# A change to a kernel

A Trainium2 kernel in raw Bass. Each change is traced through the code before it is run; then its result is given, and at the end why.

## The inputs

The reference program's inputs, by name, type and shape:

~~~text
x: float32 [64, 64, 128]
ctx_1024: float32 [64, 64, 128]
mask_BxSx1_ff1: float32 [64, 64, 1]
mask_BxSx1024_bf0: bool [64, 64, 128]
mask_Bx1xSxS2_if1: int32 [64, 1, 64, 64]
mask_Bx1xSxS2_ik0: int32 [64, 1, 64, 64]
L0_xattn_content_bias: float32 [16, 64]
L0_xattn_position_bias: float32 [16, 64]
L0_xattn_Wq: float32 [128, 1024]
L0_xattn_Wk: float32 [128, 1024]
L0_xattn_Wv: float32 [128, 1024]
L0_xattn_Wr: float32 [128, 1024]
L0_xattn_Wo: float32 [1024, 128]
L0_xattn_ln1_g: float32 [128]
L0_xattn_ln1_b: float32 [128]
L0_xattn_W1: float32 [128, 512]
L0_xattn_b1: float32 [512]
L0_xattn_W2: float32 [512, 128]
L0_xattn_b2: float32 [128]
L0_xattn_ln2_g: float32 [128]
L0_xattn_ln2_b: float32 [128]
L1_xattn_msa_Wv: float32 [8, 8]
L1_xattn_msa_Wk: float32 [8, 8]
L1_xattn_msa_Wq: float32 [8, 8]
L1_xattn_msa_Wo: float32 [128, 128]
L1_xattn_msa_bo: float32 [128]
L1_xattn_ca_Wv: float32 [8, 8]
L1_xattn_ca_Wk: float32 [8, 8]
L1_xattn_ca_Wq: float32 [8, 8]
L1_xattn_ca_Wo: float32 [128, 128]
L1_xattn_ca_bo: float32 [128]
L1_xattn_ff_W1: float32 [512, 128]
L1_xattn_ff_b1: float32 [512]
L1_xattn_ff_W2: float32 [128, 512]
L1_xattn_ff_b2: float32 [128]
L1_xattn_ln1_g: float32 [128]
L1_xattn_ln1_b: float32 [128]
L1_xattn_ln2_g: float32 [128]
L1_xattn_ln2_b: float32 [128]
L1_xattn_ln3_g: float32 [128]
L1_xattn_ln3_b: float32 [128]
L2_xattn_Wt: float32 [128, 128]
L2_xattn_bt: float32 [128]
L2_xattn_Wv: float32 [128, 128]
L2_xattn_bv: float32 [128]
L2_xattn_Wg: float32 [128, 256]
L2_xattn_bg: float32 [128]
L2_xattn_gamma: float32 [128]
L2_xattn_beta: float32 [128]
L3_xattn_sa_ln_g: float32 [128]
L3_xattn_sa_ln_b: float32 [128]
L3_xattn_sa_in_w: float32 [384, 128]
L3_xattn_sa_in_b: float32 [384]
L3_xattn_sa_out_w: float32 [128, 128]
L3_xattn_sa_out_b: float32 [128]
L3_xattn_ca_q_ln_g: float32 [128]
L3_xattn_ca_q_ln_b: float32 [128]
L3_xattn_ca_kv_ln_g: float32 [128]
L3_xattn_ca_kv_ln_b: float32 [128]
L3_xattn_ca_in_w: float32 [384, 128]
L3_xattn_ca_in_b: float32 [384]
L3_xattn_ca_out_w: float32 [128, 128]
L3_xattn_ca_out_b: float32 [128]
L3_xattn_moe_ln_g: float32 [128]
L3_xattn_moe_ln_b: float32 [128]
L3_xattn_router_w: float32 [8, 128]
L3_xattn_router_b: float32 [8]
L3_xattn_e_fc1_w: float32 [8, 512, 128]
L3_xattn_e_fc1_b: float32 [8, 512]
L3_xattn_e_fc2_w: float32 [8, 128, 512]
L3_xattn_e_fc2_b: float32 [8, 128]
~~~

## The kernel

This version passes the check below. Parts that the changes do not touch are left out, as marked.

~~~python
from contextlib import ExitStack
import numpy as np
import concourse.bass as bass
from concourse import mybir
F32 = mybir.dt.float32
F32R = mybir.dt.float32r
BF16 = mybir.dt.bfloat16
U8 = mybir.dt.uint8
I32 = mybir.dt.int32
U32 = mybir.dt.uint32
ALU = mybir.AluOpType
ACT = mybir.ActivationFunctionType
AX = mybir.AxisListType
P = 128
S = 64
D = 128
H = 16
# ... lines 18 to 21 left out
FC = FF // P
# ... lines 23 to 37 left out
def wait(e, sem, value):
    if not (isinstance(value, int) and value <= 0):
        e.wait_ge(sem, value)
def wait_alone(e, sem, value):
    wait(e, sem, value)
    e.nop(nofuse=True)
def opening(k):
    return isinstance(k, int) and k == -1
# ... lines 46 to 65 left out
def build(nc, a, out, phases=None):
# ... lines 67 to 70 left out
    with ctx:
# ... lines 72 to 74 left out
        def sem(name):
            if name not in sems:
                sems[name] = ctx.enter_context(nc.semaphore("is_" + name))
            return sems[name]
        PS = ctx.enter_context(nc.psum_tensor("PS", [P, 8, 512], F32))
# ... lines 80 to 97 left out
        no_weights = zeros[:, 0:1].unsqueeze(2).to_broadcast([P, 1, FF])
# ... lines 99 to 124 left out
        def carve(shape, start=None):
            if start is not None:
                taken[0] = start
            n = int(np.prod(shape))
            v = work[:, taken[0]:taken[0] + n]
            taken[0] += n
            assert taken[0] <= WORK, taken[0]
            if len(shape) == 2:
                v = v.rearrange("p (a b) -> p a b", a=shape[0])
            elif len(shape) == 3:
                v = v.rearrange("p (a b c) -> p a b c", a=shape[0], b=shape[1])
            elif len(shape) == 4:
                v = v.rearrange("p (a b c d) -> p a b c d", a=shape[0], b=shape[1], c=shape[2])
            return v
        loads = [(cols[:, :], a["cols"]), (rows[:, :, :], a["rows"].partition_broadcast(P)),
                 (ident[:, :], a["ident"]), (token_mask[:, :], a["token_mask"]),
                 (w_l0ff1[:, :], a["l0_W1"]), (w_l0ff2[:, :, :], a["l0_W2"]),
                 (w_l1ff1[:, :], a["l1_W1"]), (w_l1ff2[:, :, :], a["l1_W2"]),
                 (w_l2[:, :, :], a["l2_W"]), (w_router[:, :], a["router"]), (w_eb2[:, :], a["e_b2"]),
                 (X[:, :, :], a["x"].rearrange("(t b) s d -> (b s) t d", b=2))]
        loads += [(w_att[n][:, :, :], a["w_" + n]) for n in w_att]
        loads += [(w_out[n][:, :, :], a["wo_" + n]) for n in w_out]
        def meet(e, phase):
            e.drain().then_inc(sem("phase_done"), 1)
            e.wait_ge(sem("phase_done"), 5 * (phase + 1))
        def moments_vector(e, kind, count, source, stats, moments, tiles):
            wait_alone(e, sem(kind + "_moments_kept"), count - 1)
            for t in range(tiles):
                ins = e.bn_stats(stats[:, t], source(t))
            ins.then_inc(sem(kind + "_stats"), 1)
            wait_alone(e, sem(kind + "_stats"), count)
            for t in range(tiles):
                ins = e.bn_aggr(moments[:, t], stats[:, t])
            ins.then_inc(sem(kind + "_moments"), 1)
        def inv_std_pool(e, kind, count, moments, var_eps, mean, inv_std, t0, tiles):
            wait_alone(e, sem(kind + "_moments"), count)
            e.tensor_scalar(var_eps[:, 0:tiles], moments[:, 0:tiles, 1], EPS, None, ALU.add)\
                .then_inc(sem(kind + "_var_eps"), 1)
            e.tensor_tensor(mean[:, bass.ds(t0, tiles)], moments[:, 0:tiles, 0], zeros[:, 0:tiles], ALU.add)
            wait_alone(e, sem(kind + "_var_eps"), count)
            e.tensor_tensor(inv_std[:, bass.ds(t0, tiles)], var_eps[:, 0:tiles], half_power[:, 0:tiles], ALU.pow)\
                .then_inc(sem(kind + "_moments_kept"), 1)
        def x_moments_vector(e, kind, count, t0, tiles):
            moments_vector(e, kind, count, lambda t: X[:, bass.ds(t0 + t, 1)].rearrange("p a d -> p (a d)"),
                           next_stats, next_moments, tiles)
        def x_inv_std_pool(e, kind, count, t0, tiles):
            inv_std_pool(e, kind, count, next_moments, next_var_eps, tile_mean, tile_inv_std, t0, tiles)
        QK, QR, VO = (tables[:, i] for i in range(3))
        wqT = carve((H, P), 0)[0:DK]
        wkT = carve((H, P))[0:DK]
        wvT = carve((H, P))[0:DK]
        wo0 = carve((H, P))[0:DK]
        wr = carve((H, DK))
        peT = carve((KL,))
        rT = carve((H, KL))[0:DK]
        cbT = carve((H,))[0:DK]
        pbT = carve((H,))[0:DK]
        pb_wide = carve((H, P))[0:DK]
        key_bias = sb("key_bias", [P, H])
        l0_loads = [(wqT, a["l0_WqT"]), (wkT, a["l0_WkT"]), (wvT, a["l0_WvT"]), (wo0, a["l0_Wo"]),
                    (wr, a["l0_Wr"]), (peT, a["peT"]), (cbT, a["l0_cb"]), (pbT, a["l0_pb"])]
        kv_tok = carve((2, 2, D), 0)
        kvT = carve((2, 2, 2, S))
        qkT = carve((2, H, S))
        rel_sb = carve((H, KL + 1))
        rel_shifted = carve((2, 8, KL))
        probs = probs_area[:, :].rearrange("p (u b h k) -> p u b h k", u=2, b=2, h=8)
        probsT = carve((2, 8 * P))
        pkvT = carve((H, P))
        row_max = carve((2, 2, 8))
        neg_max = carve((2, 2, 8))
        row_sum = carve((2, 2, 8))
        row_inv = carve((2, 2, 8))
        mask8 = ctx.enter_context(nc.sbuf_tensor("mask8", [S, 2, 2, KL], U8))
        mask_bias = ctx.enter_context(nc.sbuf_tensor("mask_bias", [S, 2, 2, KL], BF16))
        scratch = nc.dram_tensor("rel_scratch", [2, H, S * (KL + 1)], F32, kind="Internal").ap()
        SCALE0 = float(DK) ** -0.5
        ctx_in, x_in = a["ctx"], a["x"]
        def use_head(m):
            return m if isinstance(m, int) and m < 2 else 9 * m
        def use_rel(m, g):
# ... lines 206 to 211 stand in the diff
            for dst, src in loads:
                e.dma_start(dst, src).then_inc(sem("params_loaded"), 16)
            e.wait_ge(sem("params_loaded"), 16 * len(loads))
            for dst, src in ((w_e1[:, :, :], a["e_W1"]), (w_e2[:, :, :, :], a["e_W2"])):
                e.dma_start(dst, src).then_inc(sem("experts_loaded"), 16)
            meet(e, 0)
            def load_tokens(k, u, m):
                wait_alone(e, sem("l0_context_done"), 8 * (m - 1))
                wait_alone(e, sem("l0_mask_ready"), m - 1)
                e.dma_start(kv_tok[0:S, u], ctx_in[bass.ds(2 * m, 2)].rearrange("b s d -> s b d"))\
                    .then_inc(sem(f"l0_kv_loaded{u}"), 16)
                e.dma_start(kv_tok[S:P, u], x_in[bass.ds(2 * m, 2)].rearrange("b s d -> s b d"))\
                    .then_inc(sem(f"l0_kv_loaded{u}"), 16)
# ... lines 225 to 231 stand in the diff
                        .then_inc(sem("l0_rel_written"), 16)
                wait_alone(e, sem("l0_rel_written"), 32 * m + 32)
                wait_alone(e, sem("l0_rows_done"), 4 * m)
                for hh in range(2):
                    src = scratch[:, :, S:S + S * KL].rearrange("b (n two) (q k) -> two q (b n) k", two=2, q=S)
                    e.dma_start(rel_shifted[S * hh:S * hh + S].rearrange("p b n k -> p (b n) k"), src[hh])\
                        .then_inc(sem("l0_rel_read"), 16)
            def step(k, u, head, front, back):
                n = 2 * k + u
                if head and opening(k):
                    load_tokens(k, u, n + 2)
                if front:
                    shift_relative(n + 1)
                if head and not opening(k):
                    load_tokens(k, u, n + 2)
            walk(e, NT, step)
        def l0_pool(e, c):
            e.memset(half_power[:, :], -0.5)
            e.memset(zeros[:, :], 0.0).then_inc(sem("no_weights"), 1)
            e.wait_ge(sem("params_loaded"), 16 * len(loads))
            for i in range(2):
                e.tensor_copy(twice[:, S * i:S * i + S], ident[0:S, 0:S])
            meet(e, 0)
            e.memset(rel_sb[:, :, 0:1], 0.0).then_inc(sem("l0_rel_pad"), 1)
            def step(k, u, head, front, back):
                if head:
                    m = 2 * k + u + 2
                    e.wait_ge(sem(f"l0_mask_loaded{u}"), 16 * (k + 2))
                    wait_alone(e, sem("l0_rows_done"), 4 * (m - 1))
                    e.tensor_scalar(mask_bias[:, u], mask8[:, u], MASKED, None, ALU.mult)\
                        .then_inc(sem("l0_mask_ready"), 1)
                if back:
                    n = 2 * k + u
                    x_inv_std_pool(e, "l0", n + 1, n, 1)
            walk(e, NT, step)
        def l0_tensor(e, c):
            e.wait_ge(sem("l0_weights_loaded"), 16 * len(l0_loads))
            used = [0]
            def bank():
                n = used[0]
                used[0] += 1
                wait(e, sem("l0_table_drained"), n - 1)
                return PS[:, n % 2]
            e.wait_ge(sem("l0_pb_wide"), 1)
            for q in range(4):
                o = bank()
                for i in range(4):
                    h = 4 * q + i
                    ins = e.matmul(o[0:DK, i * KL:(i + 1) * KL], wr[:, h], peT, start=True, stop=True)
                ins.then_inc(sem("l0_table_done"), 1)
            o = bank()
            for h in range(H):
                ins = e.matmul(o[:, h:h + 1], wkT[:, h], cbT[:, h:h + 1], start=True, stop=True)
            ins.then_inc(sem("l0_table_done"), 1)
            e.wait_ge(sem("l0_table_drained"), 4)
            for left, right in ((wqT, wkT), (wvT, wo0), (wqT, rT), (pb_wide, rT)):
                for q in range(4):
                    o = bank()
                    for i in range(4):
                        h = 4 * q + i
                        ins = e.matmul(o[:, i * P:(i + 1) * P], left[:, h], right[:, h], start=True, stop=True)
                    ins.then_inc(sem("l0_table_done"), 1)
            meet(e, 0)
            def step(k, u, head, front, back):
                n = 2 * k + u
                m, v = n + 1, 1 - u
                if opening(k):
# ... lines 299 to 307 stand in the diff
                    if j == 0:
                        wait(e, sem("l0_context_drained"), 8 * n)
                    elif j == 1:
                        wait(e, sem("l0_out_added"), n)
                    else:
                        wait(e, sem("l0_context_drained"), 8 * n + j - 1)
                    return PS[:, 2 + (u + j) % 2]
                def transpose_probs(b):
                    e.wait_ge(sem("l0_probs_ready"), 2 * n + b + 1)
                    for g in range(2):
                        o = drained(2 * b + g)
                        for i in range(4):
                            ins = e.transpose(o[:, i * P:i * P + P], probs[:, u, b, 4 * g + i], ident[:, :])
# ... lines 321 to 327 stand in the diff
                        ins.then_inc(sem("l0_projected"), 1)
                if back:
# ... lines 330 to 336 stand in the diff
                        o = PS[:, 4 + g]
                        wait(e, sem("l0_rows_done"), 4 * (m - 1) + g + 1)
                        e.matmul(o.rearrange("p (i k) -> p i k", i=4), twice[:, :],
                                 mask_bias[:, v, b].unsqueeze(1).to_broadcast([S, 4, KL]),
                                 start=True, stop=False, skip_group_check=True)
                        for i in range(4):
                            h = 8 * (g % 2) + 2 * i
                            ins = e.matmul(o[:, i * KL:i * KL + KL], qkT[:, b, h:h + 2],
                                           kvT[:, v, :, b], start=False, stop=(i == 3), skip_group_check=True)
                        ins.then_inc(sem("l0_scores_done"), 1)
                if back:
                    for g in range(2):
                        for b in range(2):
                            o = drained(4 + 2 * g + b)
                            e.wait_ge(sem("l0_context_drained"), 8 * n + 2 * b + g + 1)
                            e.matmul(o, kv_tok[:, u, b], probsT[:, b, 512 * g:512 * g + 512], start=True, stop=True)\
                                .then_inc(sem("l0_context_done"), 1)
                    o = drained(8)
# ... lines 355 to 367 stand in the diff
            walk(e, NT, step)
        def l0_vector(e, c):
            e.wait_ge(sem("l0_weights_loaded"), 16 * len(l0_loads))
            e.tensor_copy(pb_wide, pbT.unsqueeze(2).to_broadcast([DK, H, P])).then_inc(sem("l0_pb_wide"), 1)
            n = 0
            for q in range(4):
                e.wait_ge(sem("l0_table_done"), n + 1)
                e.tensor_copy(rT[:, 4 * q:4 * q + 4], PS[0:DK, n % 2].rearrange("p (i k) -> p i k", i=4))\
                    .then_inc(sem("l0_table_drained"), 1)
                n += 1
            e.wait_ge(sem("l0_table_done"), n + 1)
            e.tensor_copy(key_bias[:, :], PS[:, n % 2, 0:H]).then_inc(sem("l0_table_drained"), 1)
            n += 1
            for table in (QK, VO, QR, rel_bias):
                for q in range(4):
                    e.wait_ge(sem("l0_table_done"), n + 1)
                    e.tensor_copy(table[:, 4 * q:4 * q + 4], PS[:, n % 2].rearrange("p (i k) -> p i k", i=4))\
                        .then_inc(sem("l0_table_drained"), 1)
                    n += 1
            meet(e, 0)
            e.wait_ge(sem("l0_rel_pad"), 1)
            def keep_kvT(m, u):
# ... lines 390 to 396 stand in the diff
                shift = 0 if opening(k) else u
                if opening(k):
                    keep_kvT(n + 2, u)
                def normalise(b):
                    e.wait_ge(sem("l0_exp_done"), 2 * n + b + 1)
                    e.reciprocal(row_inv[:, u, b], row_sum[:, u, b]).then_inc(sem("l0_inv_ready"), 1)
                    e.wait_ge(sem("l0_inv_ready"), 2 * n + b + 1)
                    e.tensor_tensor(probs[:, u, b], probs[:, u, b],
                                    row_inv[:, u, b].unsqueeze(2).to_broadcast([P, 8, KL]), ALU.mult)\
                        .then_inc(sem("l0_probs_ready"), 1)
# ... lines 407 to 433 stand in the diff
                        b = g // 2
                        wait_alone(e, sem("l0_scores_done"), 4 * m + g + 1)
                        for i in range(4):
                            hp = 4 * (g % 2) + i
                            ins = e.tensor_tensor_reduce(probs[:, v, b, hp], PS[:, 4 + g, i * KL:i * KL + KL],
                                                         rel_shifted[:, b, hp], 1.0, LOWEST, ALU.add, ALU.max,
                                                         row_max[:, v, b, hp:hp + 1])
                        ins.then_inc(sem("l0_rows_done"), 1)
                        if g % 2:
# ... lines 443 to 454 stand in the diff
            walk(e, NT, step)
        def l0_scalar(e, c):
# ... lines 457 to 462 stand in the diff
                            j = 2 * b + g
                            e.wait_ge(sem("l0_context_done"), 8 * n + j + 1)
                            if j == 0:
                                wait(e, sem("l0_context_done"), 8 * n)
                            e.activation(probsT[:, b, 512 * g:512 * g + 512], PS[:, 2 + (u + j) % 2], ACT.Copy)\
                                .then_inc(sem("l0_context_drained"), 1)
                    wait(e, sem("l0_out_done"), n)
                    for g in range(2):
                        for b in range(2):
                            j = 4 + 2 * g + b
                            e.wait_ge(sem("l0_context_done"), 8 * n + j + 1)
                            e.activation(pkvT[:, 8 * g:8 * g + 8, S * b:S * b + S],
                                         PS[:, 2 + (u + j) % 2].rearrange("p (h q) -> p h q", h=8), ACT.Copy)\
                                .then_inc(sem("l0_context_drained"), 1)
                if front:
                    m, v = n + 1, 1 - u
                    for b in range(2):
                        e.wait_ge(sem("l0_max_ready"), 2 * m + b + 1)
                        for hp in range(8):
                            ins = e.activation(probs[:, v, b, hp], probs[:, v, b, hp], ACT.Exp,
                                               bias=neg_max[:, v, b, hp:hp + 1], scale=SCALE0,
                                               accum_out=row_sum[:, v, b, hp:hp + 1])
                        ins.then_inc(sem("l0_exp_done"), 1)
            walk(e, NT, step)
        y_tok = carve((2, D), 0)
        c_tok = carve((2, D))
        c_norm = carve((2, D))
        norm_a = carve((D,))
        norm_b = carve((D,))
        yT = carve((2, P))
        cT = carve((2, P))
        q_sb = carve((2, P))
        k_sb = carve((2, P))
        q_masked = carve((2, 2, 4, S))
        k_masked = carve((2, 2, 4, S))
        v_ones = sb("v_ones", [P, 2, 2, H, HD + 1])
        att_probs = carve((2, 2, 8, S))
        att_max = carve((2, 2, 8))
        att_probsT = carve((2, 4, P))
        den_inv = carve((2, 8))
        att_ctx = carve((2, 8, HD))
        att_ctxT = carve((2, 2, S))[0:S]
        mask_int = ctx.enter_context(nc.sbuf_tensor("mask_int", [S, 2, 2, S], I32))
        att_mask = ctx.enter_context(nc.sbuf_tensor("att_mask", [S, 2, 2, S], BF16))
        SCALE1, SCALE3 = float(D) ** -0.5, float(HD) ** -0.5
        ATT = [
            dict(name="msa", i=0, g="ln02_g", b="ln02_b", token_mask=True, mask="mask1", mi=0, cross=None,
                 bias="msa_bo", scale=SCALE1),
            dict(name="ca1", i=1, g="ln11_g", b="ln11_b", token_mask=False, mask="mask2", mi=1, cross=0,
                 bias="ca1_bo", scale=SCALE1),
            dict(name="sa", i=2, pre=("sa_g", "sa_b"), mask=None, cross=None, bias="sa_bo", scale=SCALE3,
                 qkb=("sa_bq", "sa_bk"), vb="sa_bv"),
            dict(name="ca", i=3, pre=("caq_g", "caq_b"), mask=None, cross=1, cnorm=("cakv_g", "cakv_b"),
                 bias="ca_bo", scale=SCALE3, qkb=("ca_bq", "ca_bk"), vb="ca_bv"),
        ]
        def tile(t):
            return X[:, bass.ds(t, 1)].rearrange("p a d -> p (a d)")
        def att_sync(e, c):
            cross, masked = c["cross"], c["mask"]
            def step(k, u, head, front, back, late=False):
                m = 2 * k + u + 2
                if head and cross is not None:
                    if "cnorm" in c:
                        wait_alone(e, sem("att_c_normed"), m - 1)
                    else:
                        wait_alone(e, sem("att_transposed"), c["i"] * NT + m - 1)
                        wait_alone(e, sem("ctx_moments"), m - 1)
                    e.dma_start(c_tok[:, u], ctx_in[bass.ds(2 * m, 2)].rearrange("b s d -> (b s) d"))\
                        .then_inc(sem(f"att_c_loaded{u}"), 16)
                if head and masked:
                    wait_alone(e, sem("att_mask_ready"), c["mi"] * NT + m - 1)
                    e.dma_start(mask_int[:, u], a[masked][bass.ds(2 * m, 2)].rearrange("b s k -> s b k"))\
                        .then_inc(sem(f"att_mask_loaded{u}"), 16)
            walk(e, NT, step)
        def att_pool(e, c):
            base = c["i"] * NT
            cross = c["cross"]
            def step(k, u, head, front, back, late=False):
                n = base + 2 * k + u
                if front:
# ... lines 543 to 545 left out
                    e.tensor_tensor(k_masked[:, v], k_sb[:, v].rearrange("p (b k) -> p b k", b=2).unsqueeze(2)
                                    .to_broadcast([P, 2, 4, S]),
                                    col("place").unsqueeze(1).unsqueeze(3).to_broadcast([P, 2, 4, S]), ALU.mult)\
                        .then_inc(sem("att_k_masked"), 1)
                if head:
# ... lines 551 to 559 left out
                    e.tensor_tensor(xn, xn if "pre" in c else y_tok[:, u], row(c["bias"]), ALU.add)\
# ... lines 561 to 567 left out
        def att_tensor(e, c):
# ... lines 569 to 572 left out
            def step(k, u, head, front, back, late=False):
# ... lines 574 to 606 left out
                if front:
# ... lines 608 to 611 left out
                    for b in range(2):
                        wait(e, sem("att_shifted"), 2 * m + b - 1)
                        o = PS[:, 2 + b]
                        if c["mask"]:
                            e.matmul(o.rearrange("p (i k) -> p i k", i=8), twice[:, :],
                                     att_mask[:, v, b].unsqueeze(1).to_broadcast([S, 8, S]),
# ... lines 618 to 647 left out
        def att_vector(e, c):
# ... lines 649 to 658 left out
            def mask_queries(m, v):
                e.wait_ge(sem("att_qk_kept"), m + 1)
                wait(e, sem("att_scores_done"), 2 * (m - 1))
                e.tensor_tensor(q_masked[:, v], q_sb[:, v].rearrange("p (b q) -> p b q", b=2).unsqueeze(2)
                                .to_broadcast([P, 2, 4, S]),
                                col("group").unsqueeze(1).unsqueeze(3).to_broadcast([P, 2, 4, S]), ALU.mult)\
                    .then_inc(sem("att_q_masked"), 1)
            def step(k, u, head, front, back, late=False):
                n = base + 2 * k + u
                if head:
# ... lines 669 to 682 left out
                    else:
# ... lines 684 to 690 left out
                        ins = e.scalar_tensor_tensor(to, norm_a, tile_inv_std[:, at], row(c["b"]), ALU.mult, ALU.add)
# ... lines 692 to 696 left out
                if front:
# ... lines 698 to 700 left out
                    if cross == 0:
                        moments_vector(e, "ctx", m - base + 1, lambda t: c_tok[:, v], c_stats, c_moments, 1)
                        e.tensor_reduce(pooled[:, bass.ds(2 * (m - base), 2)],
                                        cT[:, v].rearrange("p (b s) -> p b s", b=2), AX.X, ALU.add)
                    e.wait_ge(sem("att_projected"), m + 1)
                    wait(e, sem("att_pv_done"), m - 1)
                    for half in range(2):
# ... lines 708 to 710 left out
                        if "vb" in c:
                            for b in range(2):
                                vb = row(c["vb"])[r].rearrange("p (h two w) -> p h two w", two=2, w=HD)[:, :, half]
                                ins = e.tensor_tensor(to[:, 8 * b:8 * b + 8], of[:, 8 * b:8 * b + 8], vb, ALU.add)
# ... lines 715 to 717 left out
                if late:
                    e.wait_ge(sem("att_out_done"), n)
                    e.wait_ge(sem("att_base_ready"), n)
                    e.tensor_tensor(tile(n - base - 1), tile(n - base - 1), PS[:, 7, 2 * P:3 * P], ALU.add)\
# ... lines 722 to 724 left out
                if front:
                    m = n + 1
                    for b in range(2):
# ... lines 728 to 731 left out
                        e.tensor_tensor(att_probs[:, v, b], s3, att_max[:, v, b].unsqueeze(2)
                                        .to_broadcast([P, 8, S]), ALU.subtract).then_inc(sem("att_shifted"), 1)
                if back:
# ... lines 735 to 739 left out
                    e.tensor_tensor(att_ctx, pv[:, :, :, 0:HD], den_inv.unsqueeze(3).to_broadcast([P, 2, 8, HD]),
                                    ALU.mult).then_inc(sem("att_ctx_ready"), 1)
            walk_late(e, NT, step)
        def att_scalar(e, c):
            base = c["i"] * NT
            cross = c["cross"]
            def step(k, u, head, front, back, late=False):
                n = base + 2 * k + u
                if front:
# ... lines 749 to 752 left out
                    for i, (to, of) in enumerate(((q_sb, PS[:, 1, 0:P]), (k_sb, PS[:, 1, P:2 * P]))):
                        if "qkb" in c:
                            ins = e.activation(to[:, v], of, ACT.Identity, bias=col(c["qkb"][i]))
# ... lines 756 to 770 left out
                if head:
# ... lines 772 to 775 left out
                    for i, (to, of, gb) in enumerate(((yT, PS[:, 0, 0:P], c.get("pre")),
                                                      (cT, PS[:, 0, P:2 * P], c.get("cnorm")))[:1 if cross is None else 2]):
                        if gb:
                            ins = e.activation(to[:, u], of, ACT.Identity, bias=col(gb[1]), scale=col(gb[0]))
# ... lines 780 to 796 left out
        def quad_norm_vector(e, base, k, u, gb, masked, done_before):
# ... lines 798 to 816 left out
            for t in range(QT):
                ins = e.scalar_tensor_tensor(qn_b[:, t] if masked else q_tok[:, u, t], qn_a[:, t],
                                             inv(t), row(gb[1]), ALU.mult, ALU.add)
            if masked:
                ins.then_inc(sem("quad_shifted"), 1)
                e.wait_ge(sem("quad_shifted"), m + 1)
                ins = e.tensor_tensor(q_tok[:, u], qn_b, token_mask[:, bass.ds(QT * (m - base), QT)].unsqueeze(2)
                                      .to_broadcast([P, QT, D]), ALU.mult)
# ... lines 825 to 832 left out
        def quad_keep_scalar(e, base, k, u, gb=None, split=True):
            m = base + 2 * k + u + 2
            e.wait_ge(sem("quad_transposed"), m + 1)
            if gb:
                ins = e.activation(qT[:, u], PS[:, 0], ACT.Identity, bias=col(gb[1]), scale=col(gb[0]))
            else:
                ins = e.activation(qT[:, u], PS[:, 0], ACT.Copy)
            if split:
                if gb:
                    ins = e.activation(qT_hi[:, u], PS[:, 0], ACT.Identity, bias=col(gb[1]), scale=col(gb[0]))
# ... lines 843 to 857 left out
        def ff_pool(e, c):
# ... lines 859 to 862 left out
            def step(k, u, head, front, back):
                if head:
                    m = 2 * k + u + 2
                    e.wait_ge(sem("quad_normed"), c["q"] * NQ + m + 1)
                    e.tensor_tensor(tiles(m), q_tok[:, u], row(c["b2"]).unsqueeze(1).to_broadcast([P, QT, D]), ALU.add)\
                        .then_inc(sem("ff_base_ready"), 1)
                    quad_split_pool(e, c["q"] * NQ, c["i"] * NQ, k, u)
                if back:
                    n = 2 * k + u
                    x_inv_std_pool(e, "ff", c["i"] * NQ + n + 1, QT * n, QT)
                    if c["i"] == 0:
                        w, hi, lo = (x[:, bass.ds(n, 1)] for x in (w_e1, *w_e1_parts))
                        wait(e, sem("experts_loaded"), 32)
                        e.tensor_tensor(hi, w, no_weights, ALU.add).then_inc(sem("expert_rounded"), 1)
# ... lines 877 to 902 left out
        def ff_vector(e, c):
            base = c["q"] * NQ
            def step(k, u, head, front, back):
# ... lines 906 to 908 left out
                if back:
# ... lines 910 to 912 left out
                    e.tensor_tensor(xs, xs, PS[:, 5 + u].rearrange("p (t d) -> p t d", t=QT), ALU.add)\
# ... lines 914 to 917 left out
        def ff_scalar(e, c):
            e.activation(w_ff1_parts[c["i"]][0][:, :], c["w1"][:, :], ACT.Copy).then_inc(sem("ff_rounded"), 1)
            def step(k, u, head, front, back):
# ... lines 921 to 924 left out
                if front:
                    m, v = n + 1, 1 - u
                    wait(e, sem("ff_out_done"), m - 1)
                    for f in range(FC):
                        e.wait_ge(sem("ff_h_done"), FC * m + f + 1)
                        e.activation(ff_h[:, v, f], PS[:, 1 + f], ACT.Relu, bias=col(c["b1"])[:, f:f + 1])\
# ... lines 931 to 956 left out
        over_tokens = lambda x: x.unsqueeze(2).to_broadcast([P, NBU, S])
        def l2_pool(e, c):
            e.wait_ge(sem("l2_vis_kept"), 2)
            def step(k, u, head, front, back, late):
# ... lines 961 to 967 left out
                if late:
                    wait_alone(e, sem("l2_f_moments"), n)
                    e.tensor_scalar(f_var_eps, f_moments[:, :, 1], EPS, None, ALU.add).then_inc(sem("l2_f_var_eps"), 1)
# ... lines 971 to 977 left out
                if back:
                    e.wait_ge(sem("l2_gated"), n + 1)
                    e.wait_ge(sem("l2_feat_kept"), n + 1)
                    e.tensor_tensor(by_batch(fused[:, u]), by_batch(fused[:, u]), gated, ALU.add)\
# ... lines 982 to 1014 left out
        def l2_vector(e, c):
# ... lines 1016 to 1018 left out
            def step(k, u, head, front, back, late):
# ... lines 1020 to 1027 left out
                if back:
                    e.wait_ge(sem("l2_exp_done"), n + 1)
                    wait(e, sem("l2_inv_ready"), n)
                    e.tensor_reduce(l2_sum, routes[:, u], AX.X, ALU.add).then_inc(sem("l2_sum_ready"), 1)
# ... lines 1032 to 1056 left out
                if back:
# ... lines 1058 to 1063 left out
                    e.tensor_tensor(gate, gate, by_batch(PS[:, 3 + 3 * u]), ALU.add).then_inc(sem("l2_gate_summed"), 1)
# ... lines 1065 to 1073 left out
                if late:
                    e.wait_ge(sem("l2_f_scaled"), n)
                    e.wait_ge(sem("l2_f_inv_std"), n)
                    for t in range(QT):
                        ins = e.scalar_tensor_tensor(X[:, bass.ds(QT * (n - 1) + t, 1)].rearrange("p a d -> p (a d)"),
                                                     f_scaled[:, t], f_inv_std[:, t:t + 1], row("l2_b"),
                                                     ALU.mult, ALU.add)
                    ins.then_inc(sem("l2_out_ready"), 1)
                if back:
# ... lines 1083 to 1085 left out
                    e.scalar_tensor_tensor(gated, gate, 1.0, wv, ALU.add, ALU.mult).then_inc(sem("l2_gated"), 1)
# ... lines 1087 to 1092 left out
        def l2_scalar(e, c):
            e.wait_ge(sem("l2_vis_done"), 1)
            e.activation(vis, PS[:, 5, 0:NB], ACT.Identity, bias=col("bv"), scale=1.0 / S).then_inc(sem("l2_vis_kept"), 1)
# ... lines 1096 to 1098 left out
            def step(k, u, head, front, back, late):
                n = 2 * k + u
                m, v = n + 1, 1 - u
                if front:
# ... lines 1103 to 1105 left out
                    e.activation(tp[:, v], PS[:, 1], ACT.Identity, bias=col("bt")).then_inc(sem("l2_tp_ready"), 1)
                    wait(e, sem("l2_f_transposed"), m - 1)
                    e.activation(fused[:, v], qT[:, v], ACT.Copy).then_inc(sem("l2_feat_kept"), 1)
                if back:
                    e.wait_ge(sem("l2_gate_summed"), n + 1)
                    e.activation(gate, gate, ACT.Tanh, scale=0.5, bias=half_bg).then_inc(sem("l2_gate_tanh"), 1)
# ... lines 1112 to 1185 left out
        def moe_vector(e, c):
            def step(k, u, head, front, back):
                n = 2 * k + u
                m, v = n + 1, 1 - u
                if front:
                    misc = row("misc")
                    each = lambda x: x.unsqueeze(2).to_broadcast([P, QT, NE])
                    e.wait_ge(sem("moe_logits_done"), m + 1)
                    e.tensor_tensor(logits, PS[:, 1, 0:QT * NE].rearrange("p (t x) -> p t x", t=QT),
                                    misc[:, 0:NE].unsqueeze(1).to_broadcast([P, QT, NE]), ALU.add)\
# ... lines 1196 to 1208 left out
                    e.tensor_scalar(gap_den, gap_exp, 1.0, None, ALU.add).then_inc(sem("moe_den_ready"), 1)
                    e.wait_ge(sem("moe_at_f_ready"), m + 1)
                    for i in range(2):
                        ins = e.tensor_tensor(hit[:, i], misc[:, NE:2 * NE].unsqueeze(1).to_broadcast([P, QT, NE]),
# ... lines 1213 to 1224 left out
                    e.tensor_tensor(mix[:, v], hit[:, 0], hit[:, 1], ALU.add).then_inc(sem("moe_mix_ready"), 1)
                for x in range(NE):
                    if back:
# ... lines 1228 to 1232 left out
                        for t in range(QT):
                            xt = X[:, bass.ds(QT * n + t, 1)].rearrange("p a d -> p (a d)")
                            ins = e.scalar_tensor_tensor(xt, PS[:, 6 + x % 2, D * t:D * t + D], mix[:, u, t, x:x + 1], xt,
                                                         ALU.mult, ALU.add)
                        ins.then_inc(sem("moe_added"), 1)
                    if front and x == 3:
                        e.wait_ge(sem("moe_biases_done"), m + 1)
                        e.tensor_tensor(tiles(m), tiles(m), PS[:, 1].rearrange("p (t d) -> p t d", t=QT), ALU.add)\
# ... lines 1241 to 1244 left out
        def moe_scalar(e, c):
            def step(k, u, head, front, back):
# ... lines 1247 to 1252 left out
                for x in range(NE):
                    if back:
                        if x:
                            wait(e, sem("moe_down_done"), n * NE + x - 1)
                        for f in range(FC):
                            e.wait_ge(sem("moe_h_done"), (n * NE + x) * FC + f + 1)
                            e.activation(e_h[:, x % 2, f], PS[:, 2 + f], ACT.Gelu,
                                         bias=col("e_b1")[:, FC * x + f:FC * x + f + 1]).then_inc(sem("moe_h_ready"), 1)
# ... lines 1261 to 1400 left out
~~~

## The check

Each version is built for the chip and then run in the instruction-level simulator with its race detector on. The run must end, and the outputs must be finite and agree with the reference within bounds. A version can fail by a data race, a semaphore race, a deadlock, NaN or inf, wrong values, a read of memory that it has not written, or a refusal by the build. The simulator fills memory that was never written with NaN and refuses most reads of bytes that still belong to an earlier tile.

## Change 1, to the kernel above

~~~diff
--- before.py
+++ after.py
@@ -206,6 +206,10 @@
             return 2 + g if isinstance(m, int) and m == 0 else 9 * m + 1 + g
         def use_qk(m, g):
             return use_rel(m, g) + 4
+        def kept_head(m):
+            return m if isinstance(m, int) and m < 2 else 5 * m
+        def kept_rel(m, g):
+            return 2 + g if isinstance(m, int) and m == 0 else 5 * m + 1 + g
         def l0_sync(e, c):
             for i, (dst, src) in enumerate(l0_loads):
                 e.dma_start(dst, src).then_inc(sem("l0_weights_loaded"), 16)
@@ -225,7 +229,7 @@
                 e.dma_start(mask8[:, u], a["mask0"][bass.ds(2 * m, 2)].rearrange("b s k -> s b k"))\
                     .then_inc(sem(f"l0_mask_loaded{u}"), 16)
             def shift_relative(m):
-                wait_alone(e, sem("l0_projections_drained"), use_rel(m, 3) + 1)
+                wait_alone(e, sem("l0_rel_kept"), kept_rel(m, 3) + 1)
                 wait_alone(e, sem("l0_rel_read"), 32 * m)
                 for b in range(2):
                     e.dma_start(scratch[b].rearrange("h (q c) -> q h c", q=S), rel_sb[S * b:S * b + S])\
@@ -299,9 +303,14 @@
                     transpose_kv(k, u, n + 2)
                 shift = 0 if opening(k) else u
                 if front:
-                    e.wait_ge(sem("l0_projections_drained"), use_head(m) + 1)
+                    e.wait_ge(sem("l0_rel_kept"), kept_head(m) + 1)
                     for g in range(4):
-                        wait(e, sem("l0_projections_drained"), use_rel(m, g) - 1)
+                        if g == 0:
+                            wait(e, sem("l0_qk_kept"), 4 * m)
+                        elif g > 1:
+                            wait(e, sem("l0_rel_kept"), kept_rel(m, g - 2) + 1)
+                        elif opening(k):
+                            e.wait_ge(sem("l0_rel_kept"), 2)
                         e.matmul(PS[:, (shift + g) % 2], kvT[:, v, 1], QR[:, 4 * g:4 * g + 4],
                                  start=True, stop=True).then_inc(sem("l0_projected"), 1)
                 def drained(j):
@@ -321,7 +330,10 @@
                         ins.then_inc(sem("l0_context_done"), 1)
                 if front:
                     for g in range(4):
-                        wait(e, sem("l0_projections_drained"), use_qk(m, g) - 1)
+                        if g < 2:
+                            wait(e, sem("l0_rel_kept"), kept_rel(m, g + 2) + 1)
+                        else:
+                            wait(e, sem("l0_qk_kept"), 4 * m + g - 1)
                         for i in range(4):
                             ins = e.matmul(PS[:, (shift + g) % 2, i * P:i * P + P], QK[:, 4 * g + i],
                                            kvT[:, v, 1], start=True, stop=True)
@@ -330,7 +342,7 @@
                     transpose_probs(0)
                     transpose_probs(1)
                 if front:
-                    e.wait_ge(sem("l0_projections_drained"), use_qk(m, 3) + 1)
+                    e.wait_ge(sem("l0_qk_kept"), 4 * m + 4)
                     e.wait_ge(sem("l0_mask_ready"), m + 1)
                     for g in range(4):
                         b = g // 2
@@ -355,13 +367,13 @@
                     for h in range(H):
                         if h % 8 == 0:
                             e.wait_ge(sem("l0_context_drained"), 8 * n + 6 + h // 4)
+                        if h == 12 and head:
+                            transpose_kv(k, u, n + 2)
                         ins = e.matmul(o[:, 0:D], pkvT[:, h], VO[:, h], start=(h == 0), stop=(h == H - 1))
                     ins.then_inc(sem("l0_out_done"), 1)
-                if head and not opening(k):
-                    transpose_kv(k, u, n + 2)
             def transpose_kv(k, u, m):
                 e.wait_ge(sem(f"l0_kv_loaded{u}"), 32 * (k + 2))
-                wait(e, sem("l0_projections_drained"), use_head(m) - 1)
+                wait(e, sem("l0_qk_kept"), 4 * (m - 1) + 3)
                 for b in range(2):
                     ins = e.transpose(PS[:, u, b * P:b * P + P], kv_tok[:, u, b], ident[:, :])
                 ins.then_inc(sem("l0_projected"), 1)
@@ -390,7 +402,7 @@
                 e.wait_ge(sem("l0_projected"), use_head(m) + 1)
                 wait(e, sem("l0_scores_done"), 4 * (m - 1))
                 e.tensor_copy(kvT[:, u], PS[:, u, 0:2 * KL].rearrange("p (b a k) -> p a b k", b=2, a=2))\
-                    .then_inc(sem("l0_projections_drained"), 1)
+                    .then_inc(sem("l0_rel_kept"), 1)
             def step(k, u, head, front, back):
                 n = 2 * k + u
                 m, v = n + 1, 1 - u
@@ -407,27 +419,14 @@
                 if front:
                     wait(e, sem("l0_rel_written"), 32 * m)
                     for g in range(4):
-                        if g == 2 and back:
-                            normalise(0)
                         e.wait_ge(sem("l0_projected"), use_rel(m, g) + 1)
                         e.tensor_tensor(rel_sb[:, 4 * g:4 * g + 4, 1:KL + 1],
                                         PS[:, (shift + g) % 2].rearrange("p (i k) -> p i k", i=4),
                                         rel_bias[:, 4 * g:4 * g + 4], ALU.add)\
-                            .then_inc(sem("l0_projections_drained"), 1)
-                if back and not front:
+                            .then_inc(sem("l0_rel_kept"), 1)
+                if back:
                     normalise(0)
                     normalise(1)
-                if front:
-                    wait(e, sem("l0_scores_done"), 4 * m)
-                    for g in range(4):
-                        if g == 2 and back:
-                            normalise(1)
-                        e.wait_ge(sem("l0_projected"), use_qk(m, g) + 1)
-                        e.tensor_tensor(qkT[:, :, 4 * g:4 * g + 4].rearrange("p b i q -> p i b q"),
-                                        PS[:, (shift + g) % 2].rearrange("p (i b q) -> p i b q", i=4, b=2),
-                                        key_bias[:, 4 * g:4 * g + 4].unsqueeze(2).unsqueeze(3)
-                                        .to_broadcast([P, 4, 2, S]), ALU.add)\
-                            .then_inc(sem("l0_projections_drained"), 1)
                 if front:
                     e.wait_ge(sem("l0_rel_read"), 32 * m + 32)
                     for g in range(4):
@@ -443,12 +442,12 @@
                             e.wait_ge(sem("l0_rows_done"), 4 * m + g + 1)
                             e.tensor_scalar(neg_max[:, v, b], row_max[:, v, b], -SCALE0, None, ALU.mult)\
                                 .then_inc(sem("l0_max_ready"), 1)
+                if head and not opening(k):
+                    keep_kvT(n + 2, u)
                 if back:
                     e.wait_ge(sem("l0_out_done"), n + 1)
                     xn = X[:, bass.ds(n, 1)].rearrange("p a d -> p (a d)")
                     e.tensor_tensor(xn, xn, PS[:, 2 + u, 0:D], ALU.add).then_inc(sem("l0_out_added"), 1)
-                if head and not opening(k):
-                    keep_kvT(n + 2, u)
                 if back:
                     wait_alone(e, sem("l0_out_added"), n + 1)
                     x_moments_vector(e, "l0", n + 1, n, 1)
@@ -457,6 +456,18 @@
             meet(e, 0)
             def step(k, u, head, front, back):
                 n = 2 * k + u
+                if front:
+                    m = n + 1
+                    shift = 0 if opening(k) else u
+                    wait(e, sem("l0_scores_done"), 4 * m)
+                    for g in range(4):
+                        e.wait_ge(sem("l0_projected"), use_qk(m, g) + 1)
+                        for i in range(4):
+                            h = 4 * g + i
+                            ins = e.activation(qkT[:, :, h], PS[:, (shift + g) % 2, i * P:i * P + P]
+                                               .rearrange("p (b q) -> p b q", b=2), ACT.Identity,
+                                               bias=key_bias[:, h:h + 1])
+                        ins.then_inc(sem("l0_qk_kept"), 1)
                 if back:
                     for b in range(2):
                         for g in range(2):
~~~

### Trace

1. Hunks in order.
 - `kept_head`, `kept_rel`: new counts of period 5 (one kvT copy plus four rel adds per tile).
 - `l0_sync.shift_relative`: waits on `l0_rel_kept` instead of `l0_projections_drained`.
 - `l0_tensor` front, rel matmuls: waits per g on `l0_qk_kept` or `l0_rel_kept`; PS banks 0 and 1.
 - `l0_tensor` front, qk matmuls: the same two semaphores, same banks.
 - Scores: waits `l0_qk_kept` at `4 * m + 4`.
 - Out matmuls: the non-opening `transpose_kv` moves inside the loop at `h == 12`; the wait inside `transpose_kv` becomes `l0_qk_kept` at `4 * (m - 1) + 3`.
 - `keep_kvT`: increments `l0_rel_kept`.
 - `l0_vector` front: qk drains removed, `normalise` regrouped, rel adds increment `l0_rel_kept`; `keep_kvT` goes ahead of the `out_added` add.
 - `l0_scalar` front: new qk drain from PS into `qkT` with `key_bias`, incrementing `l0_qk_kept`.

2. Which tile each step handles. `n = 2 * k + u`; head serves n+2, front n+1, back n. With k = -1, `opening(k)` is true: u=0 gives n=-2 and head m=0; u=1 gives n=-1, head m=1 and front m=0. The body of `walk` is left out, but the passing counts fix the order: `use_head(m)` is m for m below 2 and `use_rel(0, g)` is `2 + g`. So heads 0 and 1 both come before rel of tile 0 in `l0_projected`. From k=0: n=0 has front 1, head 2, back 0.

3. New counts on `l0_rel_kept`. Vector order: kvT 0 (index 0), kvT 1 (index 1), rel of tile 0 (2 to 5), then at n=0 rel of tile 1 (6 to 9) and kvT 2 (10). `kept_rel(1, 0)` is 5+1 = 6 and `kept_head(2)` is 10. A middle trip m=2: rel 11 to 14, kvT 3 at 15 = 5*3. The formulas agree, and one engine makes all the increments.

4. Rel bank reuse. Opening, shift 0: g=0 uses bank 0, whose kvT 0 was copied (`kept_head(0) + 1` = 1). g=1 uses bank 1, where head 1 was transposed; `elif opening(k): e.wait_ge(sem("l0_rel_kept"), 2)` covers it. At n=0, u=0, m=1: g=0 waits `l0_qk_kept` 4, so both banks' qk readers of tile 0 are finished. g=2 waits `kept_rel(1, 0) + 1` = 7, the reader of g=0. At n=1, u=1, m=2: shift 1, g=1 lands in bank 0 where head 2 sat, and `kept_head(2) + 1` = 11 was waited for.

5. Qk bank reuse. g=0 and g=1 wait for rel g=2 and g=3 through `kept_rel(m, g + 2) + 1`. g=2 waits `4 * m + 1`, the drain of qk g=0 in the same bank; g=3 waits `4 * m + 2`. These hold.

6. `transpose_kv`, steady state. At n=0, u=0, m=2: `wait(e, sem("l0_qk_kept"), 4 * (m - 1) + 3)` asks for 7. Qk of tile 1 uses banks 0, 1, 0, 1, so bank 0's last reader is g=2, the seventh drain. The bound is exact, and those matmuls were issued earlier in the step. The o bank there is 2+u, so the `first_mm` bit clearing stays away from the open out accumulation, as the Trainium skill's PSUM page limits it to one bank.

7. `transpose_kv`, opening. Question: does the same formula hold for m=0 and m=1, when no qk tile precedes them? For m=0 the value is 4*(-1)+3 = -1, and `if not (isinstance(value, int) and value <= 0)` drops the wait. For m=1 the value is 4*0+3 = 3, so a real wait for three increments of `l0_qk_kept` is emitted.

8. Who can supply those three? Only `ins.then_inc(sem("l0_qk_kept"), 1)` in `l0_scalar`, inside `if front`. The first such drain belongs to m=0 and waits `e.wait_ge(sem("l0_projected"), use_qk(m, g) + 1)`; `use_qk(0, 0)` = 2+0+4 = 6, so it needs 7.

9. What `l0_projected` can reach first. The tensor queue does transpose 0 (count 1), then at u=1 meets `transpose_kv(k, u, n + 2)` with m=1. In the diff that call stands before `shift = 0 if opening(k) else u` and before the `if front:` rel and qk matmuls. The count stays at 1 until the wait passes. Rel and qk of tile 0 are behind it on the same queue, and the Trainium skill's architecture page gives each engine its own instruction stream, so the later matmuls cannot overtake a semaphore wait in that stream.

10. Test for escape. The replaced wait was `use_head(m) - 1`, which for m=1 is 0 and was skipped; for m=0, -1. The old expression carried the opening case, the new one does not. m is a plain int here, because `opening` requires an int k. Other waits of form m-1 with nothing added, such as `4 * (m - 1)` in `keep_kvT`, give 0 at m=1. Nothing preloads `l0_qk_kept` in printed lines, and the new name appears only in the changed hunks. The cycle is closed: tensor needs 3 scalar drains, scalar needs 7 projections, tensor has issued 1.

11. Remaining places. `qkT` in scalar waits `l0_scores_done` at 4m, so the preceding tile's scores have read it. The `key_bias` operand is a `[P, 1]` fp32 column written by the vector engine before `meet(e, 0)`, and scalar also passes `meet(e, 0)`. ScalarE may read PSUM. In the steady state `keep_kvT` before the out add needs the transpose at `h == 12`, which does not need `l0_out_added` of that tile, and an `l0_scores_done` count that the step has already waited for. Neither place adds a fault.

12. Weighing. The steady-state counts and bank handoffs are consistent. The opening wait of value 3 is unconditional and is met on every schedule, before any rel matmul of tile 0. Forecast: the run stops in the layer 0 opening with the tensor, scalar and vector engines waiting on each other, a deadlock.

Verdict before the run: it deadlocks (chance of passing: 3 in 100).

### Result

The version deadlocked.

~~~text
DeadlockException: Deadlock detected!
simulate(): machine quiescent with 57 timeline(s) still parked — deadlock:
  core 0 I-11147: parked on SemWait { wait: SyncWait { sync_type: semaphore, id: 107, ant_name: Some("is_l0_mask_loaded0"), wait_mode: sem_ge_reg, wait_value: None, wait_reg: Some("Pool_tmp_454") }, receive_overhead_ns: 8 }
  core 0 I-1702: parked on SemWait { wait: SyncWait { sync_type: semaphore, id: 168, ant_name: Some("is_l0_qk_kept"), wait_mode: sem_ge_imm, wait_value: Some(3), wait_reg: None }, receive_overhead_ns: 29 }
  core 0 I-5807: parked on SemWait { wait: SyncWait { sync_type: semaphore, id: 169, ant_name: Some("is_l0_projected"), wait_mode: sem_ge_imm, wait_value: Some(2), wait_reg: None }, receive_overhead_ns: 7 }
[cut]
~~~

## Trying a fix

Steps 7 to 10 found it. The wait for 3 on `is_l0_qk_kept` is `4 * (m - 1) + 3` in `transpose_kv` at m=1; the wait for 2 on `is_l0_projected` is `keep_kvT(1, 1)`, behind that transpose. No qk drain precedes either opening transpose, so only the opening must skip the wait.

~~~diff
--- before.py
+++ after.py
@@ -374,5 +374,6 @@
             def transpose_kv(k, u, m):
                 e.wait_ge(sem(f"l0_kv_loaded{u}"), 32 * (k + 2))
-                wait(e, sem("l0_qk_kept"), 4 * (m - 1) + 3)
+                if not opening(k):
+                    wait(e, sem("l0_qk_kept"), 4 * (m - 1) + 3)
                 for b in range(2):
                     ins = e.transpose(PS[:, u, b * P:b * P + P], kv_tok[:, u, b], ident[:, :])
~~~

Both opening transposes can issue: banks 0 and 1 were drained of the tables before `meet(e, 0)`. Then `keep_kvT` lifts `l0_rel_kept` to 2 and rel of tile 0 follows. The steady state keeps its exact wait, 7 at m=2, which the third qk drain of tile 1 supplies before the transpose at `h == 12`. The added risk is small; what remains is a race in the moved drains that the deadlock hid, though the printed counts agree. Chance of passing: 90 in 100.

The patched version passed the check.

The pass confirms that the opening runs past both transposes and that the steady-state counts satisfy the check; it was not run on a chip. The race that the forecast left open did not appear. The patch cures the fault and gives up nothing of the change: the transpose at `h == 12` and the drains in `l0_scalar` stay. No hunk was tested alone. The printed code shows no second place to mend.

## Why change 1 failed

The rule comes from the code: a wait may not need increments that depend on work queued behind it on its own engine. Before the change, the value was `use_head(m) - 1`, which is -1 and 0 for the opening heads, so `wait` skipped both. In the opening no qk drain comes before either transpose; only the table drains do, and `meet(e, 0)` orders those. A chip would hang too, since each engine runs its own instruction stream and the semaphore can never reach 3.

The trace in hindsight. Steps 7 to 9 decided it and hold: the value 3 for m=1, the need for 7 on `l0_projected`, and the count stuck at 1. Recounted, the `l0_rel_kept` order (6 to 9, then 10) and the qk bank bounds (7 for m=2) hold as well. Step 2's order rested on the left-out body of `walk`, inferred from `use_head` and `use_rel`, and the run agrees with it. The patched version, which differs by the guard alone, passes in the simulator with the steady-state counts of steps 3 to 6 and the places in step 11 in use.

To carry over. When a wait in a pipeline is moved to another semaphore or count, evaluate its formula for every prologue trip as well as for the steady state, and check that no positive value needs work queued behind the wait on its own engine.
